# A change to a kernel

A Trainium2 kernel in raw Bass. Each change is traced through the code before it is run; then its result is given, and at the end why.

## The inputs

From the reference program:

~~~python
kernel_name = 'mk_decoder_preln_d1_seqx_r4_385c3f'
~~~

The reference program's inputs, by name, type and shape:

~~~text
x: float32 [8, 256, 512]
ctx_2048: float32 [8, 256, 512]
L0_attn_Wq: float32 [512, 512]
L0_attn_bq: float32 [512]
L0_attn_Wk: float32 [512, 512]
L0_attn_bk: float32 [512]
L0_attn_Wv: float32 [512, 512]
L0_attn_bv: float32 [512]
L0_attn_Wo: float32 [512, 512]
L0_attn_bo: float32 [512]
L0_xattn_ssm_kernel: float32 [32, 512]
L0_xattn_D: float32 [32]
L0_ffn_w_router: float32 [8, 512]
L0_ffn_w1: float32 [8, 352, 512]
L0_ffn_w2: float32 [8, 512, 352]
L0_ffn_w3: float32 [8, 352, 512]
~~~

## The kernel

This version passes the check below. Parts that the changes do not touch are left out, as marked.

~~~python
from contextlib import ExitStack
import concourse.bass as bass
from concourse import mybir
P = 128
B, S, E = 8, 256, 512
TILES = B * S // P
TB = S // P
EC = E // P
H, HD = 16, 32
HG = P // HD
MH, MD = 32, 8
DIAGS = MD // 2 + 1
PAIRS = DIAGS * MD
# ... lines 14 to 17 left out
NX, F = 8, 352
FC = (F + P - 1) // P
FLAST = F - (FC - 1) * P
TOPK = 2
SLOT_TILES = TILES * TOPK + NX - 1
SLOT_COLS = SLOT_TILES + SLOT_TILES % 2
ROUNDS = (SLOT_TILES - 1) // 4
EPS = 1e-5
KPAD = P - 1 + E
# ... lines 27 to 29 left out
I32 = mybir.dt.int32
# ... lines 31 to 35 left out
def decoder_block(nc, x, w_attn, b_qkv, b_o, ctx_rev, kern_pad, skip_d, w_router, w_up, w_gate,
                  w_down, out):
    ctx = ExitStack()
    with ctx:
        arena = (nc.sbuf_base + 63) // 64 * 64
        def at(name, shape, kb, dt=F32):
            return nc.alloc_sbuf_tensor_at(name, shape, dt, offset=arena + int(kb * KB))
        def sem(name):
            return ctx.enter_context(nc.semaphore(name))
        X = at("X", [P, TILES, E], 0)
        QX = at("QX", [P, EC, B * S], 32)
        ident = at("ident", [P, P], 200)
        mhalf = at("mhalf", [P, TB], 200.5)
        carrier = at("carrier", [P, 64], 200.75)
        carried = [0, 0]
        V_, Q_, K_, O_ = range(4)
        wraw = at("wraw", [P, 4, EC, E], 32)
        whi = at("whi", [P, 4, EC, E], 64, F32R)
        wlo = at("wlo", [P, 4, EC, E], 96, F32R)
        HI_AT = (1, 2, 3, 0)
        bias_tab = at("bias_tab", [P, H, S], 128)
        hn = at("hn", [P, TB, E], 144)
        hTh = at("hTh", [P, EC, S], 148, F32R)
        hTl = at("hTl", [P, EC, S], 152, F32R)
        qT, kT, oTh, oTl, v = [], [], [], [], []
        for n in range(2):
            qT.append(at(f"qT{n}", [P, H // HG, S], 156 + 8 * n))
            kT.append(at(f"kT{n}", [P, H // HG, S], 160 + 8 * n))
            oTh.append(at(f"oTh{n}", [P, EC, S], 156 + 8 * n, F32R))
            oTl.append(at(f"oTl{n}", [P, EC, S], 160 + 8 * n, F32R))
            v.append(at(f"v{n}", [P, TB, E], 172 + 4 * n))
        NE = 6
# ... lines 68 to 70 left out
        dist_i = at("dist_i", [P, S], 190, I32)
        bo_b = at("bo_b", [P, E], 198)
# ... lines 73 to 82 left out
        rs1 = at("rs1", [P, TB], 207.3125)
        ve2 = at("ve2", [P, TB], 207.375)
        rs2 = at("rs2", [P, TB], 207.4375)
        cx = at("cx", [P, EC * B, MH, MW], 72)
        NS = 4
        strip = at("strip", [P, NS, E], 120)
        KV = 4
        kv = at("kv", [P, KV, EC * B, PAIRS], 128)
        qe = at("qe", [P, 2, EC * B, MW], 64)
# ... lines 92 to 105 stand in the diff
        topx = at("topx", [P, TILES, 8], CB + 9.5)
        padded = at("padded", [P, 2 * TILES, NX], CB + 10, F32R)
        picked = padded[:, TILES:2 * TILES, :]
        hot = at("hot", [P, TOPK, TILES, NX], CB + 11)
        zsum = at("zsum", [P, TILES], 202)
        zrec = at("zrec", [P, TILES], 202.0625)
        psum2 = at("psum2", [P, TILES], 202.125)
        prec2 = at("prec2", [P, TILES], 202.1875)
        gate = at("gate", [P, TILES, TOPK], 202.25)
        idxf = at("idxf", [P, TOPK, TILES], 202.375)
        slotf = at("slotf", [P, TOPK, TILES], 202.5)
        slot = at("slot", [P, TOPK, TILES], 202.625, I32)
        sdiv = at("sdiv", [P, TOPK, TILES], 202.75, I32)
        smod = at("smod", [P, TOPK, TILES], 202.875, I32)
        sdivf = at("sdivf", [P, TOPK, TILES], 203)
        smodf = at("smodf", [P, TOPK, TILES], 203.125)
        cnt = at("cnt", [P, NX], 203.25)
        count = at("count", [P, NX], 203.28125)
        ntile = at("ntile", [P, NX], 203.3125)
        cumt = at("cumt", [P, NX], 203.34375)
# ... lines 126 to 131 stand in the diff
        dummy = at("dummy", [P, 1], 200.53125)
        padm = at("padm", [P, SLOT_COLS], 201)
        destf = at("destf", [P, SLOT_COLS], 201.25)
        dest = at("dest", [P, SLOT_COLS], 207.25, I32)
        iota16 = at("iota16", [P, TILES], 204.34375)
        iota_j = at("iota_j", [P, SLOT_COLS], 204.5)
        le8 = at("le8", [P, NX, NX], 204.75)
        st3 = at("st3", [P, 2, 6], 205)
        mv3 = at("mv3", [P, 2, 2], 205.0625)
# ... lines 141 to 144 left out
        tok_i = at("tok_i", [P, TILES], 205.3125, I32)
        iota_ji = at("iota_ji", [P, SLOT_COLS], 205.5, I32)
        wr = at("wr", [P, EC, NX], 205.75)
# ... lines 148 to 152 left out
        ones = at("ones", [P, P], 32, F32R)
        upper = at("upper", [P, P], 32.5, F32R)
        upper_f = at("upper_f", [P, P], 35)
        cmp = at("cmp", [P, SLOT_TILES * NX], 33)
        hot_p = at("hot_p", [P, TOPK * TILES, P], 35, F32R)
        hot_j = at("hot_j", [P, TOPK * TILES, SLOT_COLS], 51, F32R)
        hot_f = at("hot_f", [P, TOPK * TILES, SLOT_COLS], 56)
        HOT_TILES = 4
        HOT_PARTS = TILES // HOT_TILES
# ... lines 162 to 174 stand in the diff
        h3_t = h3_d.rearrange("(t p) e -> p t e", p=P)
        sum_t = sum_d.rearrange("(t p) e -> p t e", p=P)
        x_in0, x_in1, x_in = sem("x_in0"), sem("x_in1"), sem("x_in")
        w_in = [sem(f"w_in{m}") for m in range(4)]
        small_in = sem("small_in")
        wsplit_hi, wsplit_lo = sem("wsplit_hi"), sem("wsplit_lo")
        consts = sem("consts")
        tab_scaled, tab_ready = sem("tab_scaled"), sem("tab_ready")
        ln1 = {k: sem(f"ln1_{k}") for k in ("stats", "aggr", "var", "rstd", "out")}
# ... lines 184 to 195 left out
        strip_fixed, kv_ready, qe_ready = sem("strip_fixed"), sem("kv_ready"), sem("qe_ready")
        wrapped = sem("wrapped")
        y_full, y_read, mixed = sem("y_full"), sem("y_read"), sem("mixed")
        x2T_full, x2_ready = sem("x2T_full"), sem("x2_ready")
        ln3 = {k: sem(f"ln3_{k}") for k in ("stats", "aggr", "var", "rstd", "out")}
        h3_stored = [sem(f"h3_stored{r}") for r in range(NH)]
        h3T_full, h3T_ready = sem("h3T_full"), sem("h3T_ready")
        lgT_full, lgT_ready, logits_full = sem("lgT_full"), sem("lgT_ready"), sem("logits_full")
        tables = sem("tables")
# ... lines 205 to 214 stand in the diff
        down_full, yo_ready = sem("down_full"), sem("yo_ready")
        x2_stored, added, sent = sem("x2_stored"), sem("added"), sem("sent")
        dcol_ready, hot_g_ready = sem("dcol_ready"), sem("hot_g_ready")
        gates_full, gates_ready = sem("gates_full"), sem("gates_ready")
        block = ctx.enter_context(nc.Block())
        MISC = (0, 1)
        SB = (2, 3)
        PB = (4, 5)
        OB = (6, 7)
# ... lines 224 to 247 left out
        def run_turns(engine, turn):
            turn(0, 0, wo=False)
            with engine.Fori(0, (B - 4) // 2) as i:
# ... lines 251 to 259 left out
        def windows(a, dims, start=0):
            return bass.AP(tensor=a.tensor, offset=a.offset + start, ap=[list(a.ap[0])] + dims)
        def mixer_rows(h):
            q = QX[:, :, :].rearrange("p c (b h i) -> p (c b) h i", b=B, h=MH)
            return q[:, :, bass.ds(h, 1), :].squeeze(2)
# ... lines 265 to 267 left out
        def _(sp):
            sp.dma_start(X[:, 0:TB, :], x_t[:, 0:TB, :]).then_inc(x_in0, 16)
            for m in range(4):
                if m == O_:
                    sp.dma_start(X[:, TB:2 * TB, :], x_t[:, TB:2 * TB, :]).then_inc(x_in1, 16)
                sp.dma_start(wraw[:, m, :, :], w_attn[m]).then_inc(w_in[m], 16)
                if m == 0:
                    sp.dma_start(bqkv_c[:, :, :], b_qkv).then_inc(small_in, 16)
                    sp.dma_start(bo_b[:, :], b_o.partition_broadcast(P)).then_inc(small_in, 16)
                    sp.dma_start(d_b[:, :], skip_d.partition_broadcast(P)).then_inc(small_in, 16)
                    sp.dma_start(wr[:, :, :], w_router).then_inc(small_in, 16)
            sp.dma_start(X[:, 2 * TB:TILES, :], x_t[:, 2 * TB:TILES, :]).then_inc(x_in, 16)
            sp.wait_ge(q_ready, GROUPS * B)
            sp.wait_ge(k_ready, GROUPS * B)
            sp.dma_start(cx[:, :, :, :], ctx_rev).then_inc(cx_in, 16)
            def load_strip(h, r, first=False):
                if not first:
                    sp.wait_ge(y_full, h - NS + 1)
                src = kern_pad[bass.ds(h, 1), :]
                src = bass.AP(tensor=src.tensor, offset=src.offset, ap=[[1, P], [1, E]])
                sp.dma_start(strip[:, r, :], src).then_inc(strip_in[r], 16)
# ... lines 289 to 317 stand in the diff
            sp.wait_ge(sent, 16 * COPIES)
        @block.gpsimd
        def _(pool):
            pool.memset(ident[:, :], 0.0).then_inc(consts, 1)
            pool.memset(mhalf[:, :], -0.5).then_inc(consts, 1)
            pool.iota(dist_i[:, :], pattern=[[1, S]], base=-P, channel_multiplier=-1).then_inc(consts, 1)
            pool.wait_ge(consts, 3)
            pool.affine_select(out=ident[:, :], in_=ident[:, :], compare_op=ALU.not_equal, fill=1.0,
                               base=0, pattern=[[-1, P]], channel_multiplier=1).then_inc(consts, 1)
            pool.tensor_copy(dist[:, :], dist_i[:, :]).then_inc(consts, 1)
            def carry():
                carried[1] = (carried[1] + 1) % 16
                pool.tensor_tensor(carrier[:, 48 + carried[1]:49 + carried[1]], mhalf[:, 0:1], mhalf[:, 0:1], ALU.add)
# ... lines 331 to 333 left out
            def add_bo(b):
                pool.wait_ge(ln1["out"], TB * b + TB)
                xs = X[:, bass.ds(TB * b, TB), :]
                pool.tensor_tensor(xs, xs, bo_b[:, :].unsqueeze(1).to_broadcast([P, TB, E]),
# ... lines 338 to 373 left out
            pool.affine_select(out=anti[:, :], in_=anti[:, :], compare_op=ALU.not_equal, fill=1.0,
                               base=-(P - 1), pattern=[[1, P]], channel_multiplier=1).then_inc(consts, 1)
            pool.wait_ge(cx_in, 16)
            def products(h, r, free):
                if free:
                    pool.wait_ge(y_full, h - KV + 1)
                c = cx[:, :, bass.ds(h, 1), :].squeeze(2)
                pool.tensor_tensor(kv[:, r, :, :].rearrange("p n (d i) -> p n d i", d=DIAGS),
# ... lines 382 to 387 stand in the diff
                products(h, h, False)
# ... lines 389 to 394 stand in the diff
                pool.tensor_tensor(rs3[:, c:c + 1], ve3[:, c:c + 1], mhalf[:, 0:1], ALU.pow)\
                    .then_inc(ln3["rstd"], 1)
            pool.wait_ge(x2T_full, TILES)
            pool.memset(ones[:, :].bitcast(F32), 1.0).then_inc(tables, 1)
            pool.memset(upper_f[:, :], 1.0).then_inc(tables, 1)
            pool.memset(padded[:, 0:TILES, :].bitcast(F32), 0.0).then_inc(tables, 1)
            pool.wait_ge(tables, 11)
            pool.affine_select(out=upper_f[:, :], in_=upper_f[:, :], compare_op=ALU.is_gt, fill=0.0,
# ... lines 403 to 410 left out
            def gather(j, r, free):
                if free:
                    pool.wait_ge(xT_full, j - 3)
                pool.tensor_copy(gcol[:, r:r + 1], idx[:, bass.ds(j, 1)]).then_inc(gcol_ready, 1)
                pool.wait_ge(gcol_ready, j + 1)
                carry()
                pool.indirect_dma_start(
                    out=xg[:, r, :], out_offset=None, in_=h3_d[:, :],
                    in_offset=bass.IndirectOffsetOnAxis(ap=gcol[:, r:r + 1], axis=0),
                ).then_inc(gathered[r], 16)
# ... lines 421 to 427 stand in the diff
                pool.indirect_dma_start(
                    out=sum_d[:, :], out_offset=bass.IndirectOffsetOnAxis(ap=dcol[:, r:r + 1], axis=0),
                    in_=yo[:, r, :], in_offset=None, compute_op=ALU.add,
                ).then_inc(added, 16)
            for r in range(4):
                gather(r, r, False)
            for j in range(4, LAG + 4):
                gather(j, j % 4, True)
                if j >= LAG:
                    scatter(j - LAG, (j - LAG) % 4)
            with pool.Fori(0, (SLOT_TILES - LAG - 4) // 4) as i:
# ... lines 439 to 441 left out
            for j in range((SLOT_TILES - LAG) // 4 * 4, SLOT_TILES):
                if j + LAG < SLOT_TILES:
# ... lines 444 to 446 left out
        def _(act_e):
            def emptied(n, i, dst, signal, **kw):
                act_e.wait_ge(misc_full, n + 1)
                src = ps[:, MISC[i], :]
                if len(dst.shape) == 3:
                    src = src.rearrange("p (c q) -> p c q", c=EC)
                act_e.activation(dst, src, ACT.Copy).then_inc(signal, 1)
# ... lines 454 to 459 left out
            def x1T_out(b, n):
                for t in range(TB):
                    emptied(n + t, t, QX[:, :, bass.ds(S * b + P * t, P)], qx_ready)
            def k_out(n, g, par):
                act_e.wait_ge(misc_full, n + 2)
                act_e.activation(kT[par][:, g, :], ps[:, MISC[1], 0:S], ACT.Identity,
                                 bias=bqkv_c[:, 1, g:g + 1]).then_inc(k_ready, 1)
            def oT_hi(b, k, par):
                act_e.wait_ge(av_done, GROUPS * b + 2 * k + 2)
                for g in (2 * k, 2 * k + 1):
                    act_e.activation(oTh[par][:, g, :], ps[:, OB[k], S * (g % 2):S * (g % 2) + S],
                                     ACT.Identity, bias=bqkv_c[:, 2, g:g + 1]).then_inc(ot_hi, 1)
            def move_pT(b, h):
                act_e.wait_ge(pt_full, H * b + h + 1)
                act_e.activation(pT[:, h % NE, :], ps[:, PB[h % 2], 0:3 * P],
                                 ACT.Copy).then_inc(pt_act, 1)
            def exps(b, g):
                act_e.wait_ge(nm_ready, H // 2 * b + g + 1)
                for h in (2 * g, 2 * g + 1):
                    for t in range(TB):
                        s_t = sc[:, h % NE, P * t:P + 2 * P * t]
                        ins = act_e.activation(s_t, s_t, ACT.Exp, bias=nm[:, h, t:t + 1],
                                               accum_out=sums[:, h, t:t + 1])
                    ins.then_inc(p_ready, 1)
            def weights_hi(m):
                act_e.wait_ge(w_in[m], 16)
                act_e.activation(whi[:, HI_AT[m], :, :], wraw[:, m, :, :], ACT.Copy).then_inc(wsplit_hi, 1)
# ... lines 487 to 491 left out
            act_e.wait_ge(small_in, 16 * 4)
# ... lines 493 to 515 left out
                        hT_hi(u + pos["hT"])
                oT_hi(b, 1, par)
            run_turns(act_e, turn)
            x1T_out(B - 1, UNITS_END + TB)
            def widen(h, r, free):
                if free:
                    act_e.wait_ge(y_read, h - 1)
                q = mixer_rows(h)
                act_e.activation(qe[:, r % 2, :, 0:MD], q, ACT.Copy)
# ... lines 525 to 535 stand in the diff
                    act_e.wait_ge(logits_full, 4 * q - 4)
                act_e.activation(lgT[:, q % 2, :], ps[0:NX, 5 + q % 2, :], ACT.Copy).then_inc(lgT_ready, 1)
            for t in range(TILES):
                act_e.wait_ge(h3T_full, t + 1)
                if t >= 2:
                    act_e.wait_ge(lgT_full, t - 1)
                act_e.activation(h3T[:, t % 2, :, :], ps[:, 2 + t % 2, :].rearrange("p (c q) -> p c q", c=EC),
                                 ACT.Copy).then_inc(h3T_ready, 1)
                if t % 4 == 0 and t >= 4:
                    lgT_out(t // 4 - 1)
            lgT_out(TILES // 4 - 1)
            act_e.wait_ge(shifted, 1)
            act_e.activation(topx[:, :, :], topx[:, :, :], ACT.Exp).then_inc(numer, 1)
            def rows_T(j, r, free):
# ... lines 550 to 557 stand in the diff
                    act_e.wait_ge(gu_ready, j - 1)
                act_e.activation(act[:, r % 2, :], ps[:, 1, 0:F], ACT.Silu).then_inc(act_ready, 1)
            def rows_out(j, r, free):
                act_e.wait_ge(down_full, j + 1)
                if free:
                    act_e.wait_ge(added, 16 * (j - 3))
                act_e.activation(yo[:, r, :], ps[:, 4 + r % 2, :], ACT.Copy,
                                 scale=gslot[:, bass.ds(j, 1)]).then_inc(yo_ready, 1)
            rows_T(0, 0, False)
            for j in range(4):
                silu(j, j, j >= 2)
                rows_T(j + 1, (j + 1) % 4, j + 1 >= 2)
                if j == 1:
                    act_e.wait_ge(gates_ready, 1)
                if j >= 1:
                    rows_out(j - 1, j - 1, False)
            with act_e.Fori(1, ROUNDS) as i:
# ... lines 575 to 578 left out
            for j in range(4 * ROUNDS, SLOT_TILES):
                silu(j, j % 4, True)
                if j + 1 < SLOT_TILES:
                    rows_T(j + 1, (j + 1) % 4, True)
                rows_out(j - 1, (j - 1) % 4, True)
            rows_out(SLOT_TILES - 1, (SLOT_TILES - 1) % 4, True)
        @block.vector
        def _(dve):
            def carry():
                carried[0] = (carried[0] + 1) % 48
                dve.memset(carrier[:, carried[0]:carried[0] + 1], 0.0)
# ... lines 590 to 598 left out
            def layer_out(ln, src, dst, mv, rs, n):
                dve.wait_ge(ln["rstd"], n + 1)
                for t in range(TB):
                    dve.tensor_scalar(dst[:, t, :], src(t), mv[:, t, 0:1], rs[:, t:t + 1],
                                      ALU.subtract, ALU.mult).then_inc(ln["out"], 1)
            def x_tile(b):
                return lambda t: X[:, bass.ds(TB * b + t, 1), :].squeeze(1)
            def hT_lo(b):
                for t in range(TB):
                    dve.wait_ge(ht_hi, TB * b + t + 1)
                    cols = slice(P * t, P * t + P)
                    dve.tensor_tensor(hTl[:, :, cols], ps[:, MISC[t], :].rearrange("p (c q) -> p c q", c=EC),
                                      hTh[:, :, cols].bitcast(F32), ALU.subtract).then_inc(ht_lo, 1)
# ... lines 612 to 642 left out
            def oT_lo(b, k, par):
                dve.wait_ge(ot_hi, GROUPS * b + 2 * k + 2)
                for g in (2 * k, 2 * k + 1):
                    dve.scalar_tensor_tensor(out=oTl[par][:, g, :],
# ... lines 647 to 649 left out
                                             op0=ALU.add, op1=ALU.subtract).then_inc(ot_lo, 1)
            def add_attention(b, t, n):
                dve.wait_ge(xb_ready, b + 1)
                dve.wait_ge(misc_full, n + 1)
                xs = X[:, bass.ds(TB * b + t, 1), :].squeeze(1)
# ... lines 655 to 662 left out
            def weights_lo(m):
                dve.wait_ge(wsplit_hi, m + 1)
                dve.tensor_tensor(wlo[:, m, :, :], wraw[:, m, :, :], whi[:, HI_AT[m], :, :].bitcast(F32),
                                  ALU.subtract).then_inc(wsplit_lo, 1)
# ... lines 667 to 721 left out
            def prepare(h, r):
                dve.wait_ge(strip_in[r], 16 if isinstance(h, int) and h < NS else 4 * (h - r) + 16)
                dve.scalar_tensor_tensor(out=strip[:, r, 0:P], in0=anti[:, :],
                                         scalar=d_b[:, bass.ds(h, 1)], in1=strip[:, r, 0:P],
                                         op0=ALU.mult, op1=ALU.add).then_inc(strip_fixed, 1)
            def contract(h, r):
# ... lines 728 to 730 left out
                dims = [[MW, EC * B]]
                def grid(a, start, pitch, rows, width):
                    return a[:, :, start:start + rows * pitch]\
# ... lines 734 to 753 left out
            dve.wait_ge(qx_ready, TILES)
            for h in range(NS - 1):
                prepare(h, h)
            with dve.Fori(0, MH // NS - 1) as i:
                for r in range(NS):
                    prepare(NS * i + r + NS - 1, (r + NS - 1) % NS)
                    contract(NS * i + r, r)
            for h in range(MH - NS, MH):
                if h + NS - 1 < MH:
                    prepare(h + NS - 1, (h + NS - 1) % NS)
                contract(h, h % NS)
            def normalise(t):
                dve.wait_ge(ln3["rstd"], t + 1)
                if t >= NH:
                    dve.wait_ge(h3T_full, t - NH + 1)
                    dve.wait_ge(h3_stored[t % NH], 16 * (t // NH))
                dve.tensor_scalar(h3[:, t % NH, :], X[:, t, :], mv3[:, t % 2, 0:1],
                                  rs3[:, t % 2:t % 2 + 1], ALU.subtract, ALU.mult)\
                    .then_inc(ln3["out"], 1)
            for t in range(TILES):
                dve.wait_ge(x2T_full, t + 1)
                dve.tensor_tensor(X[:, t, :], ps[:, t % 2, :], X[:, t, :], ALU.add).then_inc(x2_ready, 1)
                if t >= 1:
                    normalise(t - 1)
# ... lines 778 to 791 left out
            dve.wait_ge(logits_full, TILES)
# ... lines 793 to 799 left out
            dve.tensor_tensor(topx[:, :, :], top[:, :, :], top[:, :, 0:1].to_broadcast([P, TILES, 8]),
                              ALU.subtract).then_inc(shifted, 1)
            step(dve.tensor_copy(idxf[:, :, :], topi[:, :, 0:TOPK].rearrange("p t k -> p k t")))
            for k in range(TOPK):
                ins = dve.tensor_tensor(hot[:, k, :, :], iota8[:, :].unsqueeze(1).to_broadcast([P, TILES, NX]),
                                        idxf[:, k, :].unsqueeze(2).to_broadcast([P, TILES, NX]),
# ... lines 806 to 813 left out
            step(dve.tensor_tensor(gate[:, :, :], topx[:, :, 0:TOPK],
                                   zrec[:, :].unsqueeze(2).to_broadcast([P, TILES, TOPK]), ALU.mult))
            step(dve.tensor_reduce(psum2[:, :], gate[:, :, :], AX.X, ALU.add))
            step(dve.reciprocal(prec2[:, :], psum2[:, :]))
            step(dve.tensor_tensor(gate[:, :, :], gate[:, :, :],
                                   prec2[:, :].unsqueeze(2).to_broadcast([P, TILES, TOPK]), ALU.mult))
# ... lines 820 to 826 left out
            step(dve.tensor_tensor(c3, count[:, :].unsqueeze(2).to_broadcast([P, NX, TILES]),
                                   iota16[:, :].unsqueeze(1).to_broadcast([P, NX, TILES]), ALU.is_gt))
            step(dve.tensor_reduce(ntile[:, :], c3, AX.X, ALU.add))
            c3 = cmp[:, 0:NX * NX].rearrange("p (e k) -> p e k", e=NX)
            step(dve.tensor_tensor(c3, ntile[:, :].unsqueeze(1).to_broadcast([P, NX, NX]), le8[:, :, :],
                                   ALU.mult))
            step(dve.tensor_reduce(cumt[:, :], c3, AX.X, ALU.add))
            step(dve.tensor_tensor(base[:, :], cumt[:, :], ntile[:, :], ALU.subtract))
            step(dve.scalar_tensor_tensor(out=ranks[:, :, :],
                                          in0=base[:, :].unsqueeze(1).to_broadcast([P, TILES, NX]),
# ... lines 837 to 843 left out
            step(dve.tensor_single_scalar(smod[:, :, :], slot[:, :, :], P - 1, ALU.bitwise_and))
            dve.tensor_copy(sdivf[:, :, :], sdiv[:, :, :])
            step(dve.tensor_copy(smodf[:, :, :], smod[:, :, :]))
            for k in range(TOPK):
                pairs = slice(TILES * k, TILES * k + TILES)
                step(dve.tensor_tensor(hot_f[:, pairs, :],
                                       iota_j[:, :].unsqueeze(1).to_broadcast([P, TILES, SLOT_COLS]),
                                       sdivf[:, k, :].unsqueeze(2).to_broadcast([P, TILES, SLOT_COLS]),
                                       ALU.is_equal))
                dve.tensor_tensor(hot_j[:, pairs, :], hot_f[:, pairs, :],
                                  tok[:, :].unsqueeze(2).to_broadcast([P, TILES, SLOT_COLS]), ALU.mult)
                for q in range(HOT_PARTS):
                    t = slice(HOT_TILES * q, HOT_TILES * q + HOT_TILES)
                    dve.tensor_tensor(hot_p[:, TILES * k + HOT_TILES * q:TILES * k + HOT_TILES * (q + 1), :],
                                      iota128[:, :].unsqueeze(1).to_broadcast([P, HOT_TILES, P]),
                                      smodf[:, k, t].unsqueeze(2).to_broadcast([P, HOT_TILES, P]),
                                      ALU.is_equal).then_inc(hot_ready, 1)
            c3 = cmp[:, :].rearrange("p (j e) -> p j e", e=NX)
            step(dve.tensor_tensor(c3, cumt[:, :].unsqueeze(1).to_broadcast([P, SLOT_TILES, NX]),
# ... lines 863 to 868 stand in the diff
                                          in1=ps[:, 7, 0:SLOT_COLS], op0=ALU.mult, op1=ALU.add))
            step(dve.tensor_scalar(dest[:, :], destf[:, :], -1.0, None, ALU.add))
            dve.tensor_single_scalar(idx[:, :], dest[:, :], B * S - 1, ALU.bitwise_and).then_inc(idx_ready, 1)
            step(dve.tensor_tensor(gsplit[:, 1, :, :], gate[:, :, :].rearrange("p t k -> p k t"),
                                   gsplit[:, 0, :, :].bitcast(F32), ALU.subtract))
            dve.wait_ge(x2_stored, 16 * TILES)
            for k in range(TOPK):
                pairs = slice(TILES * k, TILES * k + TILES)
                for i in range(2):
                    dve.tensor_tensor(hot_g[:, pairs, i, :], hot_f[:, pairs, :],
                                      gsplit[:, i, k, :].bitcast(F32).unsqueeze(2)
                                      .to_broadcast([P, TILES, SLOT_COLS]),
                                      ALU.mult).then_inc(hot_g_ready, 1)
# ... lines 882 to 887 stand in the diff
                    dve.wait_ge(down_full, j - 1)
                dve.tensor_copy(guT[:, r % 2, 0:FC - 1, :],
                                ps[:, 3, 0:(FC - 1) * P].rearrange("p (c q) -> p c q", q=P))
                dve.tensor_copy(guT[0:FLAST, r % 2, FC - 1, :], ps[0:FLAST, 3, (FC - 1) * P:FC * P])\
                    .then_inc(guT_ready, 1)
            def gated(j, r, free):
                dve.wait_ge(act_ready, j + 1)
                dve.wait_ge(gate_full, j + 1)
                if free:
# ... lines 897 to 913 stand in the diff
            def three_pass(dst, parts, n):
                for c in range(n):
                    for i in range(3):
                        lhs, rhs = parts(c, i)
                        mm = pe.matmul(dst, lhs, rhs, start=(c == 0 and i == 0),
                                       stop=(c == n - 1 and i == 2))
                return mm
            def w_of(i, m, c, cols=slice(0, E)):
                return wlo[:, m, c, cols] if i == 2 else whi[:, HI_AT[m], c, cols]
            def transposes(t):
                for c in range(EC):
                    mm = pe.transpose(ps[:, MISC[t], P * c:P * c + P], hn[:, t, P * c:P * c + P], ident[:, :])
                mm.then_inc(misc_full, 1)
            def rows_projection(hi, lo, m, t):
                three_pass(ps[:, MISC[t], :],
                           lambda c, i: ((hi, lo, hi)[i][:, c, P * t:P * t + P], w_of(i, m, c)), EC)\
# ... lines 930 to 934 left out
            def project_qk(b, g, emptied):
                for n, m in enumerate((Q_, K_)):
                    if isinstance(b, int) and b == 0 and g == 0:
# ... lines 938 to 940 left out
                    three_pass(ps[:, MISC[n], 0:S],
                               lambda c, i: (w_of(i, m, c, cols), (hTh, hTl, hTh)[i][:, c, :]), EC)\
# ... lines 943 to 951 left out
            def score(b, h, par, first):
# ... lines 953 to 956 left out
                if not (first and h < 2):
                    pe.wait_ge(s_read, H * b + h - 1)
                rows = slice(HD * (h % HG), HD * (h % HG) + HD)
                for t in range(TB):
                    mm = pe.matmul(ps[:, SB[h % 2], P * t:P + 2 * P * t], qT[par][rows, g, P * t:P * t + P],
                                   kT[par][rows, g, 0:P + P * t], start=True, stop=True)
                mm.then_inc(s_full, 1)
            def moved(b, h):
                pe.wait_ge(pt_act if pt_on_act(h) else pt_dve, pt_count(b, h, pt_on_act(h)))
            def probs_T(b, h):
# ... lines 967 to 969 left out
                for i in range(3):
                    mm = pe.transpose(ps[:, PB[h % 2], P * i:P * i + P], sc[:, h % NE, P * i:P * i + P],
                                      ident[:, :])
                mm.then_inc(pt_full, 1)
            def values(b, g, par):
# ... lines 975 to 978 left out
                for t in range(TB):
                    for h in range(HG * g, HG * g + HG):
                        o = ps[HD * (h % HG):HD * (h % HG) + HD, OB[h // HB], :]
                        q0 = S * (g % 2)
                        mm = pe.matmul(o[:, q0 + P * t:q0 + S], v[par][:, t, HD * h:HD * h + HD],
                                       pT[:, h % NE, 2 * P * t:2 * P + P * t], start=(t == 0),
                                       stop=(t == TB - 1))
                mm.then_inc(av_done, 1)
# ... lines 987 to 1042 left out
            def convolve(h, r, free):
# ... lines 1044 to 1047 left out
                for lo in range(EC):
                    for m in range(lo + 1):
                        mm = pe.matmul(convolved(r)[:, B * lo:B * lo + B, 0:PAIRS],
# ... lines 1051 to 1053 left out
                mm.then_inc(y_full, 1)
# ... lines 1055 to 1058 left out
            with pe.Fori(1, MH // KV) as i:
                for r in range(KV):
                    convolve(KV * i + r, r, True)
            pe.wait_ge(mixed, MH)
            def x2_T(t):
                if t >= 2:
                    pe.wait_ge(x2_ready, t - 1)
                for c in range(EC):
                    mm = pe.transpose(ps[:, t % 2, P * c:P * c + P], QX[:, c, P * t:P * t + P], ident[:, :])
                mm.then_inc(x2T_full, 1)
            def h3_T(t):
# ... lines 1070 to 1072 left out
                for c in range(EC):
                    mm = pe.transpose(ps[:, 2 + t % 2, P * c:P * c + P], h3[:, t % NH, P * c:P * c + P],
                                      ident[:, :])
                mm.then_inc(h3T_full, 1)
            def router(t):
# ... lines 1078 to 1081 left out
                for c in range(EC):
                    mm = pe.matmul(ps[0:NX, 5 + t // 4 % 2, q:q + P], wr[:, c, :], h3T[:, t % 2, c, :],
                                   start=(c == 0), stop=(c == EC - 1))
                mm.then_inc(lgT_full, 1)
            def logits_back(q):
                pe.wait_ge(lgT_ready, q + 1)
                for t in range(4 * q, 4 * q + 4):
                    pe.transpose(ps[:, 4, NX * t:NX * t + NX], lgT[:, q % 2, P * (t % 4):P * (t % 4) + P],
                                 ident[0:NX, 0:NX]).then_inc(logits_full, 1)
# ... lines 1091 to 1107 left out
            for n in range(TOPK * TILES):
                if n % HOT_TILES == 0:
                    pe.wait_ge(hot_ready, n // HOT_TILES + 1)
                mm = pe.matmul(ps[:, 7, 0:SLOT_COLS], hot_p[:, n, :], hot_j[:, n, :],
                               start=(n == 0), stop=(n == TOPK * TILES - 1))
            mm.then_inc(idx_full, 1)
            for n in range(TOPK * TILES):
                if n % TILES == 0:
                    pe.wait_ge(hot_g_ready, 2 * (n // TILES) + 2)
                mm = pe.matmul(ps[:, 6, 0:2 * SLOT_COLS], hot_p[:, n, :],
                               hot_g[:, n, :, :].rearrange("p i j -> p (i j)"),
# ... lines 1119 to 1138 stand in the diff
                if free:
                    pe.wait_ge(guT_ready, j)
                for c in range(FC):
                    k = P if c < FC - 1 else FLAST
# ... lines 1143 to 1150 stand in the diff
                for c in range(FC):
                    k = P if c < FC - 1 else FLAST
                    mm = pe.matmul(ps[:, 4 + r % 2, :], guT[0:k, r % 2, c, :],
# ... lines 1154 to 1172 stand in the diff
            with pe.Fori(1, ROUNDS) as i:
                for r in range(4):
                    expert_tile(4 * i + r, r)
# ... lines 1176 to 1182 stand in the diff
    import concourse.bacc as _bacc
    from concourse.bass_utils import run_bass_kernel_spmd as _run
    arrays = laid_out(inputs)
    nc = _bacc.Bacc("TRN2", target_bir_lowering=False, num_devices=1)
    args = [nc.dram_tensor(n, a.shape, mybir.dt.from_np(a.dtype), kind="ExternalInput").ap()
            for n, a in arrays.items()]
    out = nc.dram_tensor("out", (B, S, E), F32, kind="ExternalOutput").ap()
    decoder_block(nc, *args, out)
    r = _run(nc, [arrays], core_ids=[0])
    return r.results[0]["out"]
def laid_out(inputs):
# ... lines 1194 to 1203 left out
    c = g["ctx_2048"].transpose(2, 0, 1).reshape(EC, P, B, S)[:, ::-1]
    c = c.transpose(1, 0, 2, 3).reshape(P, EC * B, MH, MD)
    ctx_rev = np.concatenate([c, c[..., :MW - MD]], -1)
    kern = g["L0_xattn_ssm_kernel"]
    kern_pad = np.concatenate([np.zeros((MH, P - 1), kern.dtype), kern], 1)
    out = {
# ... lines 1210 to 1212 left out
        "w_up": experts(g["L0_ffn_w1"].transpose(0, 2, 1)),
        "w_gate": experts(g["L0_ffn_w3"].transpose(0, 2, 1)),
        "w_down": experts(g["L0_ffn_w2"].transpose(0, 2, 1)),
    }
    return {k: np.ascontiguousarray(a) for k, a in out.items()}
~~~

## The check

Each version is built for the chip and then run in the instruction-level simulator with its race detector on. The run must end, and the outputs must be finite and agree with the reference within bounds. A version can fail by a data race, a semaphore race, a deadlock, NaN or inf, wrong values, a read of memory that it has not written, or a refusal by the build. The simulator fills memory that was never written with NaN and refuses most reads of bytes that still belong to an earlier tile.

## Change 1, to the kernel above

~~~diff
--- before.py
+++ after.py
@@ -92,14 +92,17 @@
         terms = at("terms", [P, EC * B, TERMS], 148)
         anti = at("anti", [P, P], 201)
         d_b = at("d_b", [P, MH], 201.5)
-        wd = at("wd", [P, NX, FC, E], 64)
-        wg = at("wg", [P, NX, EC, F], 112)
-        wu = at("wu", [P, NX, EC, F], 156)
-        CB = 64
+        xraw = at("xraw", [P, 2, EC * F], 160)
+        xlo = at("xlo", [P, 2, EC * F], 160, F32R)
+        xhi = at("xhi", [P, 2, EC * F], 171, F32R)
+        NW = 4
+        whl = at("whl", [P, NW, 2, 2, EC * F], 64, F32R)
+        wd = at("wd", [P, NW, FC, E], 152)
+        CB = 176
         NH = 4
         h3 = at("h3", [P, NH, E], CB)
-        h3T = at("h3T", [P, 2, EC, P], 146)
-        lgT = at("lgT", [NX, 2, 4 * P], 150.5)
+        h3T = at("h3T", [P, 2, EC, P], CB + 12)
+        lgT = at("lgT", [NX, 2, 4 * P], CB + 16)
         logits = at("logits", [P, TILES, NX], CB + 8)
         top = at("top", [P, TILES, 8], CB + 8.5)
         topi = at("topi", [P, TILES, 8], CB + 9, U32)
@@ -126,6 +129,8 @@
         base = at("base", [P, NX], 203.375)
         eidf = at("eidf", [P, SLOT_TILES], 203.5)
         eid = at("eid", [P, SLOT_TILES], 203.75, I32)
+        cum_i = at("cum_i", [P, NX], 203.6875, I32)
+        place = at("place", [P, SLOT_TILES], 205.5, I32)
         idx = at("idx", [P, SLOT_COLS], 204, I32)
         tok = at("tok", [P, TILES], 204.25)
         iota8 = at("iota8", [P, NX], 204.3125)
@@ -162,13 +167,15 @@
         hot_g = at("hot_g", [P, TOPK * TILES, 2, SLOT_COLS], 19, F32R)
         NG = 4
         xg = at("xg", [P, NG, E], 0)
-        xgT = at("xgT", [P, 2, EC, P], 8)
-        act = at("act", [P, 2, F], 12)
-        gu = at("gu", [P, 2, F], 15)
-        guT = at("guT", [P, 2, FC, P], 18)
-        yo = at("yo", [P, 4, E], 21)
+        xgTh = at("xgTh", [P, 2, EC, P], 8, F32R)
+        xgTl = at("xgTl", [P, 2, EC, P], 12, F32R)
+        act = at("act", [P, 2, F], 16)
+        gu = at("gu", [P, 2, F], 19)
+        guT = at("guT", [P, 2, FC, P], 22)
+        yo = at("yo", [P, 4, E], 25)
         ps = ctx.enter_context(nc.psum_tensor("ps", [P, 8, 512], F32))
         h3_d = nc.dram_tensor("h3_rows", [B * S, E], F32, kind="Internal").ap()
+        split_d = nc.dram_tensor("split_weights", [P, NX, 2, 2, EC * F], F32, kind="Internal").ap()
         sum_d = nc.dram_tensor("sum_rows", [B * S + P, E], F32, kind="Internal").ap()
         x_t = x.rearrange("b (t p) e -> p (b t) e", p=P)
         out_rows = out.rearrange("b s e -> (b s) e")
@@ -205,10 +212,14 @@
         route, shifted, numer = sem("route"), sem("shifted"), sem("numer")
         picked_ready, ranks_full = sem("picked_ready"), sem("ranks_full")
         hot_ready, idx_full, idx_ready = sem("hot_ready"), sem("idx_full"), sem("idx_ready")
-        wx_in, wx_late = sem("wx_in"), sem("wx_late")
+        xraw_in = [sem("xraw_in0"), sem("xraw_in1")]
+        xhi_ready = [sem("xhi_ready0"), sem("xhi_ready1")]
+        xlo_ready = [sem("xlo_ready0"), sem("xlo_ready1")]
+        xsplit_stored = [sem("xsplit_stored0"), sem("xsplit_stored1")]
+        w_loaded = sem("w_loaded")
         gcol_ready = sem("gcol_ready")
         gathered = [sem(f"gathered{r}") for r in range(4)]
-        xT_full, xT_ready = sem("xT_full"), sem("xT_ready")
+        xT_full, xT_hi, xT_lo = sem("xT_full"), sem("xT_hi"), sem("xT_lo")
         up_full, gate_full = sem("up_full"), sem("gate_full")
         act_ready, gu_ready = sem("act_ready"), sem("gu_ready")
         guT_full, guT_ready = sem("guT_full"), sem("guT_ready")
@@ -289,29 +300,49 @@
             sp.wait_ge(x1_ready, TB * B)
             for h in range(NS):
                 load_strip(h, h, first=True)
+            def load_raw(e, m):
+                if not (isinstance(e, int) and e == 0):
+                    sp.wait_ge(xsplit_stored[m], 32 * e)
+                sp.dma_start(xraw[:, m, :].unsqueeze(1), (w_up, w_gate)[m][:, bass.ds(e, 1), :, :]
+                             .rearrange("p e c f -> p e (c f)")).then_inc(xraw_in[m], 16)
+            def store_split(e, m):
+                sp.wait_ge(xlo_ready[m], e + 1)
+                for i, part in enumerate((xhi, xlo)):
+                    sp.dma_start(split_d[:, bass.ds(e, 1), m, i, :], part[:, m, :].bitcast(F32).unsqueeze(1))\
+                        .then_inc(xsplit_stored[m], 16)
             sp.wait_ge(qx_ready, TILES)
+            for m in range(2):
+                load_raw(0, m)
             with sp.Fori(1, MH // NS) as i:
                 for r in range(NS):
                     load_strip(NS * i + r, r)
-                sp.dma_start(wu[:, bass.ds(i, 1), :, :], w_up[:, bass.ds(i, 1), :, :]).then_inc(wx_in, 16)
-            COPIES = 4
-            LATE = 2
+                    (store_split, load_raw)[r % 2](i - (r + 1) % 2, r // 2)
+            for m in range(2):
+                store_split(NX - 1, m)
+            def load_expert(e):
+                sp.dma_start(whl[:, e % NW, :, :, :].bitcast(F32), split_d[:, e, :, :, :]).then_inc(w_loaded, 16)
+                sp.dma_start(wd[:, e % NW, :, :], w_down[:, e, :, :]).then_inc(w_loaded, 16)
+            for m in range(2):
+                sp.wait_ge(xsplit_stored[m], 32 * NX)
             sp.wait_ge(mixed, MH)
-            sp.dma_start(wu[:, 0, :, :], w_up[:, 0, :, :]).then_inc(wx_in, 16)
             for t in range(TILES):
                 sp.wait_ge(ln3["out"], t + 1)
                 sp.dma_start(h3_t[:, t, :], h3[:, t % NH, :]).then_inc(h3_stored[t % NH], 16)
                 sp.dma_start(sum_t[:, t, :], X[:, t, :]).then_inc(x2_stored, 16)
-                if t % 4 == 3:
-                    sp.dma_start(wg[:, t // 4, :, :], w_gate[:, t // 4, :, :]).then_inc(wx_in, 16)
-            for e in range(LATE, NX):
-                sp.dma_start(wd[:, e, :, :], w_down[:, e, :, :]).then_inc(wx_in, 16)
-            sp.wait_ge(logits_full, TILES)
-            for e in range(TILES // 4, NX):
-                sp.dma_start(wg[:, e, :, :], w_gate[:, e, :, :]).then_inc(wx_in, 16)
+                if t % 5 == 0 and t < 5 * (NW - 1):
+                    if t:
+                        sp.wait_ge(w_loaded, 32 * (t // 5))
+                    load_expert(t // 5)
+            sp.wait_ge(w_loaded, 32 * (NW - 1))
+            load_expert(NW - 1)
             sp.wait_ge(idx_ready, 1)
-            sp.dma_start(wd[:, 0:LATE, :, :], w_down[:, 0:LATE, :, :]).then_inc(wx_late, 16)
+            for e in range(NW, NX):
+                before = sp.value_load(cum_i[0:1, e - NW:e - NW + 1], min_val=0, max_val=SLOT_TILES)
+                sp.wait_ge(yo_ready, before + 1)
+                sp.wait_ge(w_loaded, 32 * e)
+                load_expert(e)
             sp.wait_ge(added, 16 * SLOT_TILES)
+            COPIES = 4
             for n in range(COPIES):
                 rows = slice(B * S // COPIES * n, B * S // COPIES * (n + 1))
                 sp.dma_start(out_rows[rows, :], sum_d[rows, :]).then_inc(sent, 16)
@@ -382,6 +413,10 @@
                                    c[:, :, 0:MD].unsqueeze(2).to_broadcast([P, EC * B, DIAGS, MD]),
                                    windows(c, [[MW * MH, EC * B], [1, DIAGS], [1, MD]]),
                                    ALU.mult).then_inc(kv_ready, 1)
+            def low_parts(e, m):
+                pool.wait_ge(xhi_ready[m], e + 1)
+                pool.tensor_tensor(xlo[:, m, :], xraw[:, m, :], xhi[:, m, :].bitcast(F32),
+                                   ALU.subtract).then_inc(xlo_ready[m], 1)
             for h in range(KV):
                 if h == KV - 1:
                     pool.wait_ge(qx_ready, TILES)
@@ -389,6 +424,10 @@
             with pool.Fori(1, MH // KV) as i:
                 for r in range(KV):
                     products(KV * i + r, r, True)
+                    if r % 2 == 0:
+                        low_parts(i - 1, r // 2)
+            for m in range(2):
+                low_parts(NX - 1, m)
             for t in range(TILES):
                 c = t % 2
                 pool.wait_ge(ln3["var"], t + 1)
@@ -421,7 +460,7 @@
             def scatter(j, r):
                 pool.tensor_copy(dcol[:, r:r + 1], dest[:, bass.ds(j, 1)]).then_inc(dcol_ready, 1)
                 pool.wait_ge(dcol_ready, j + 1)
-                pool.wait_ge(yo_ready, j + 1)
+                pool.wait_ge(yo_ready, j + 2)
                 if not (isinstance(j, int) and j == 0):
                     pool.wait_ge(added, 16 * j)
                 carry()
@@ -525,11 +564,17 @@
                 act_e.activation(qe[:, r % 2, :, MD:MW], q[:, :, 0:MW - MD], ACT.Copy)\
                     .then_inc(qe_ready, 1)
             act_e.wait_ge(qx_ready, TILES)
-            for h in range(2):
-                widen(h, h, False)
-            with act_e.Fori(1, MH // 2) as i:
-                for r in range(2):
-                    widen(2 * i + r, r, True)
+            def high_parts(e, m):
+                act_e.wait_ge(xraw_in[m], 16 * e + 16)
+                act_e.activation(xhi[:, m, :], xraw[:, m, :], ACT.Copy).then_inc(xhi_ready[m], 1)
+            def widen_4(i, first=False):
+                for r in range(4):
+                    widen(4 * i + r, r, not (first and r < 2))
+                    if r >= 2:
+                        high_parts(i, r - 2)
+            widen_4(0, first=True)
+            with act_e.Fori(1, NX) as i:
+                widen_4(i)
             def lgT_out(q):
                 act_e.wait_ge(lgT_full, 4 * q + 4)
                 if q >= 2:
@@ -550,8 +595,8 @@
                 act_e.wait_ge(xT_full, j + 1)
                 if free:
                     act_e.wait_ge(gate_full, j - 1)
-                act_e.activation(xgT[:, r % 2, :, :], ps[:, 0, :].rearrange("p (c q) -> p c q", c=EC),
-                                 ACT.Copy).then_inc(xT_ready, 1)
+                act_e.activation(xgTh[:, r % 2, :, :], ps[:, 0, :].rearrange("p (c q) -> p c q", c=EC),
+                                 ACT.Copy).then_inc(xT_hi, 1)
             def silu(j, r, free):
                 act_e.wait_ge(up_full, j + 1)
                 if free:
@@ -863,6 +908,8 @@
                                    iota_j[:, 0:SLOT_TILES].unsqueeze(2).to_broadcast([P, SLOT_TILES, NX]), ALU.is_le))
             step(dve.tensor_reduce(eidf[:, :], c3, AX.X, ALU.add))
             step(dve.tensor_scalar(eid[:, :], eidf[:, :], float(NX - 1), None, ALU.min))
+            dve.tensor_single_scalar(place[:, :], eid[:, :], NW - 1, ALU.bitwise_and)
+            dve.tensor_copy(cum_i[:, :], cumt[:, :])
             dve.wait_ge(idx_full, 1)
             step(dve.tensor_scalar(padm[:, :], ps[:, 7, 0:SLOT_COLS], 0.0, None, ALU.is_equal))
             step(dve.scalar_tensor_tensor(out=destf[:, :], in0=padm[:, :], scalar=dummy[:, 0:1],
@@ -882,6 +929,12 @@
             dve.wait_ge(gates_full, 1)
             step(dve.tensor_copy(glo[:, :], ps[:, 6, SLOT_COLS:2 * SLOT_COLS]))
             dve.tensor_tensor(gslot[:, :], ps[:, 6, 0:SLOT_COLS], glo[:, :], ALU.add).then_inc(gates_ready, 1)
+            dve.wait_ge(gates_ready, 1)
+            dve.memset(carrier[:, 0:1], 0.0).then_inc(yo_ready, 1)
+            def rows_lo(j, r):
+                dve.wait_ge(xT_hi, j + 1)
+                dve.tensor_tensor(xgTl[:, r % 2, :, :], ps[:, 0, :].rearrange("p (c q) -> p c q", c=EC),
+                                  xgTh[:, r % 2, :, :].bitcast(F32), ALU.subtract).then_inc(xT_lo, 1)
             def rows_gu_T(j, r, free):
                 dve.wait_ge(guT_full, j + 1)
                 if free:
@@ -897,17 +950,22 @@
                     dve.wait_ge(guT_full, j - 1)
                 dve.tensor_tensor(gu[:, r % 2, :], ps[:, 2, 0:F], act[:, r % 2, :], ALU.mult)\
                     .then_inc(gu_ready, 1)
+            rows_lo(0, 0)
             for j in range(4):
                 if j >= 1:
                     rows_gu_T(j - 1, j - 1, j - 1 >= 2)
                 gated(j, j, j >= 2)
+                rows_lo(j + 1, (j + 1) % 4)
             with dve.Fori(1, ROUNDS) as i:
                 for r in range(4):
                     rows_gu_T(4 * i + r - 1, (r - 1) % 4, True)
                     gated(4 * i + r, r, True)
+                    rows_lo(4 * i + r + 1, (r + 1) % 4)
             for j in range(4 * ROUNDS, SLOT_TILES):
                 rows_gu_T(j - 1, (j - 1) % 4, True)
                 gated(j, j % 4, True)
+                if j + 1 < SLOT_TILES:
+                    rows_lo(j + 1, (j + 1) % 4)
             rows_gu_T(SLOT_TILES - 1, (SLOT_TILES - 1) % 4, True)
         @block.tensor
         def _(pe):
@@ -1119,20 +1177,21 @@
                                start=(n == 0), stop=(n == TOPK * TILES - 1))
             mm.then_inc(gates_full, 1)
             pe.wait_ge(idx_ready, 1)
-            pe.wait_ge(wx_in, 16 * (3 * NX - 2))
-            def expert(j):
-                return pe.value_load(eid[0:1, bass.ds(j, 1)], min_val=0, max_val=NX - 1)
+            def ring_place(j):
+                return pe.value_load(place[0:1, bass.ds(j, 1)], min_val=0, max_val=NW - 1)
             def rows_T(j, r, free):
                 pe.wait_ge(gathered[r], 4 * (j - r) + 16)
                 if free:
-                    pe.wait_ge(xT_ready, j)
+                    pe.wait_ge(xT_lo, j)
                 for c in range(EC):
                     mm = pe.transpose(ps[:, 0, P * c:P * c + P], xg[:, r, P * c:P * c + P], ident[:, :])
                 mm.then_inc(xT_full, 1)
-            def up(j, r, e, w, bank_w, full):
+            def up(r, e, m, bank_w, full):
                 for c in range(EC):
-                    mm = pe.matmul(ps[:, bank_w, 0:F], xgT[:, r % 2, c, :],
-                                   w[:, bass.ds(e, 1), c, :].squeeze(1), start=(c == 0), stop=(c == EC - 1))
+                    for i, (rows, part) in enumerate(((xgTh, 0), (xgTh, 1), (xgTl, 0))):
+                        mm = pe.matmul(ps[:, bank_w, 0:F], rows[:, r % 2, c, :],
+                                       whl[:, bass.ds(e, 1), m, part, F * c:F * c + F].squeeze(1),
+                                       start=(c == 0 and i == 0), stop=(c == EC - 1 and i == 2))
                 mm.then_inc(full, 1)
             def hidden_T(j, r, free):
                 pe.wait_ge(gu_ready, j + 1)
@@ -1143,8 +1202,6 @@
                     mm = pe.transpose(ps[0:k, 3, P * c:P * c + P], gu[:, r % 2, P * c:P * c + k], ident[:, :])
                 mm.then_inc(guT_full, 1)
             def down(j, r, e, free):
-                if isinstance(j, int) and j == 0:
-                    pe.wait_ge(wx_late, 16)
                 pe.wait_ge(guT_ready, j + 1)
                 if free:
                     pe.wait_ge(yo_ready, j - 1)
@@ -1154,19 +1211,21 @@
                                    wd[0:k, bass.ds(e, 1), c, :].squeeze(1), start=(c == 0), stop=(c == FC - 1))
                 mm.then_inc(down_full, 1)
             def expert_tile(j, r, first=False, last=False):
-                e = expert(j)
-                pe.wait_ge(xT_ready, j + 1)
+                e = pe.value_load(eid[0:1, bass.ds(j, 1)], min_val=0, max_val=NX - 1)
+                pe.wait_ge(w_loaded, 32 * e + 32)
+                e = ring_place(j)
+                pe.wait_ge(xT_lo, j + 1)
                 if not first:
                     pe.wait_ge(act_ready, j)
-                up(j, r, e, wu, 1, up_full)
+                up(r, e, 0, 1, up_full)
                 if not first:
                     hidden_T(j - 1, (r - 1) % 4, not (isinstance(j, int) and j == 1))
                     pe.wait_ge(gu_ready, j)
-                up(j, r, e, wg, 2, gate_full)
+                up(r, e, 1, 2, gate_full)
                 if not last:
                     rows_T(j + 1, (r + 1) % 4, True)
                 if not first:
-                    down(j - 1, (r - 1) % 4, expert(j - 1), not (isinstance(j, int) and j <= 2))
+                    down(j - 1, (r - 1) % 4, ring_place(j - 1), not (isinstance(j, int) and j <= 2))
             rows_T(0, 0, False)
             for j in range(4):
                 expert_tile(j, j, first=(j == 0))
@@ -1176,7 +1235,7 @@
             for j in range(4 * ROUNDS, SLOT_TILES):
                 expert_tile(j, j % 4, last=(j == SLOT_TILES - 1))
             hidden_T(SLOT_TILES - 1, (SLOT_TILES - 1) % 4, True)
-            down(SLOT_TILES - 1, (SLOT_TILES - 1) % 4, expert(SLOT_TILES - 1), True)
+            down(SLOT_TILES - 1, (SLOT_TILES - 1) % 4, ring_place(SLOT_TILES - 1), True)
         return nc
 def kernel(**inputs):
     import numpy as _np
~~~

### Trace

**Step 1. The diff, hunk by hunk.**
- Layout: resident `wd`/`wg`/`wu` go. New are `xraw`, `xlo` (same bytes), `xhi`, a four-place ring `whl` and `wd`, and `CB` moves from 64 to 176, which moves `h3` and the routing tables; `h3T` and `lgT` go to `CB + 12` and `CB + 16`.
- Small tables: `cum_i` and `place` are added.
- Expert phase: `xgT` splits into `xgTh`/`xgTl`; `act`, `gu`, `guT`, `yo` shift; DRAM `split_d` is new.
- Semaphores: `xraw_in`, `xhi_ready`, `xlo_ready`, `xsplit_stored`, `w_loaded`, `xT_hi`, `xT_lo` replace `wx_in`, `wx_late`, `xT_ready`.
- SP: `load_raw`/`store_split` inside the mixer loop, then ring loads, then reloads paced by `yo_ready`.
- Pool: `low_parts`; `scatter` waits `j + 2`.
- ACT: `widen_4` with `high_parts`; `rows_T` writes `xgTh`.
- DVE: `place`, `cum_i`, an extra `yo_ready` increment, `rows_lo`.
- PE: three-pass `up`, ring place, `w_loaded` wait, `xT_lo` waits.

**Step 2. Byte ranges (KiB per partition).**
EC·F = 1408 elements, which is 5.5 KiB. `xraw`/`xlo` take 160 to 171. `xhi` takes 171 to 182, with part m=1 at 176.5 to 182. `whl` is 16 × 5.5 = 88, so 64 to 152. `wd` is 4 × 6 = 24, so 152 to 176. `h3` is 4 × 2 = 8, so 176 to 184. `logits` through `hot` fill 184 to 188, `h3T` 188 to 192, `lgT` 192 to 196.
Two overlaps need ordering: `wd` with `xraw`/`xhi`, and `h3` with `xhi`. `TERMS` is left out, so the end of `terms` against 160 cannot be formed.

**Step 3. Does the split pipeline run through?**
For i=1, SP does strip 4, `store_split(0, 0)`, strip 5, `load_raw(1, 0)`, strip 6, `store_split(0, 1)`, strip 7, `load_raw(1, 1)`. The first store waits for `xlo_ready[0]` ≥ 1, from `low_parts(0, 0)` after `products(4)`, which needs `y_full` ≥ 1. It also needs `high_parts(0, 0)`, after `widen(2)`, which needs `y_read` ≥ 1; that read follows `prepare(3)`, and strip 3 was loaded before the loop. No cycle.
For i=7, `high_parts(7, 0)` follows `widen(30)` and wants `load_raw(7, 0)`, issued after strip 29 (`y_full` ≥ 26) and the 224 count on `xsplit_stored[0]`. That also proceeds. `high_parts(7, m)` in ACT's last trip and, after the loops, `low_parts(7, m)` and `store_split(7, m)` match.

**Step 4. Reuse of `xraw` and `xhi` within the pipeline.**
`load_raw(e, m)` waits `sp.wait_ge(xsplit_stored[m], 32 * e)`. Both stores of every earlier expert have incremented by then and nothing later is in flight on that semaphore, so the full count is exact. ACT writes `xhi` only after `xraw_in[m]` reaches 16e + 16, which follows that wait. Inside the loop the buffers are guarded.

**Step 5. Who guards `wd` and `whl` against earlier tenants?**
SP waits `xsplit_stored[m]` at 32·NX = 256, then `mixed` at 32, before `load_expert(0)`. The stores that read `xhi` and `xlo` are therefore complete before SP loads `wd`. `whl` covers `qe`, `cx`, `strip`, `kv` and the start of `terms`, whose uses end with the last mix. That overlap is ordered.

**Step 6. Who guards `h3` against the stores of `xhi`?**
The writer of `h3` is DVE: `dve.tensor_scalar(h3[:, t % NH, :], X[:, t, :], ...)`. At t=0 it writes 176 to 178. The last `store_split(7, 1)` reads `xhi[:, 1, :]` at 176.5 to 182 by DMA. The common bytes are 176.5 to 178, and t=1 and t=2 reach further into it.
The waits of `normalise(0)` are `ln3["rstd"]` ≥ 1; the `h3T_full` and `h3_stored` waits apply only for t ≥ 4. `rstd` comes from Pool after `low_parts(7, 1)` in Pool's program. This shows at most that Pool read `xhi` and raised `xlo_ready[1]` to 8. That value only permits SP to issue the DMA; it does not show that the DMA has read its source.
The other path is `x2T_full`, from PE after `mixed` ≥ 32. `mixed` follows strips, convolutions and contractions; the last strip, 31, is issued before `store_split(7, m)`.
`xsplit_stored` is waited on only by SP, in `load_raw` and in the loop before `mixed`. SP's next increments, `h3_stored`, `x2_stored` and `w_loaded`, come after `ln3["out"]` or on loads that DVE's first normalise does not wait for. Left-out lines are unchanged and cannot name `xsplit_stored`, a new semaphore.
The Trainium skill's DMA page says that the ordering available is the completion semaphore. No such wait lies between this DMA read and the DVE write, so the two accesses are unordered.

**Step 7. Was this range safe in the earlier layout?**
There `h3` sat at 64 to 72 over `qe`, whose readers end before `mixed`. Moving `CB` to 176 and placing `xhi` to 182 brings in a DMA reader whose completion DVE never learns of. If the write lands early, the stored high part of `w_gate` for expert 7 is damaged too.

**Step 8. The extra `yo_ready` increment.**
DVE adds 1 after `gates_ready`, so the count is outputs plus 1. `scatter` was raised to `j + 2`. `down` still has `pe.wait_ge(yo_ready, j - 1)`, now one output looser: is bank 4 + r%2 written while ACT reads it?
`down(j)` runs in `expert_tile(j + 1)` after `act_ready` ≥ j + 1, that is after `silu(j)`. ACT's order puts `rows_out(j - 2)` before `silu(j)`, and the PSUM page calls the ScalarE queue strict FIFO. The last `down(30)` follows `gu_ready` 31, hence `silu(30)`, after `rows_out(28)`. The bank is guarded by that chain.
ACT's first increment needs `down_full`, hence `guT_ready` from DVE after its memset, so the two incrementers are ordered.

**Step 9. Ring reload.**
For e=4 SP reads `cum_i[0]`, waits `yo_ready` ≥ before + 1, then `w_loaded` ≥ 128. Outputs 0 to before−1 imply that all `up` and `down` reads of expert 0 finished. `cum_i` and `place` precede `idx_ready` on DVE, with waited steps between. PE waits `32 * e + 32`; loads are serialised by 32-steps, so the count is exact.

**Step 10. Split rows and operands.**
`rows_lo` reads bank 0 after `xT_hi`, and PE rewrites bank 0 only after `xT_lo` ≥ j; ACT and DVE are thereby kept apart there. `xgTh`/`xgTl` are F32R, as is `whl`, filled through `.bitcast(F32)`, so the DMA does not cast. The operands of Pool's `low_parts` are all in SBUF.

**Step 11. Weighing.**
One fault stands: DVE's `h3` writes against the DMA read of `xhi[:, 1, :]` in `store_split(7, 1)`. It may be harmless in timing, since mixing and layer-norm work lies between, but no semaphore orders it, and the race detector is on. It is met at the first normalise, before the expert phase. The forecast is a data race in SBUF.

Verdict before the run: it fails with a data race (chance of passing: 9 in 100).

### Result

The version failed with a data race.

~~~text
RaceCondition: Single-core race (core 0)
WRITE(h3_101) without proper synchronization with prior op READ(xhi_98) that updates xsplit_stored0 to 240, but this WRITE only waited on xsplit_stored0 >= 224. The prior op is SDMA packets on HWDGE queue of SP (qSPDynamicHW) engines 0,1,2,3,4,5,6,7,8,9,10,11,12,13,14,15 (#88 on engine 0).
Prior Instruction I-275 :  SP DMACopy wait:S[xlo_ready0]>=8 out=[dt.float32@split_weights_set+39424:[[45056, 128], [1, 1408]]] in=[dt.float32@xhi_98_set:[[2816, 128], [1, 1408]]] queue=qSPDynamicHW mode=Copy oob_is_err=True cce_op=AluOpType.bypass single_packet=False ant_dge_precooked=True  update:S[xsplit_stored0]+=16
Current Instruction I-3512 : DVE TensorScalarPtr wait:S[ln3_rstd]>=1 out=[dt.float32@h3_101_set:[[2048, 128], [1, 512]]] in=[dt.float32@X_49_set:[[8192, 128], [1, 512]], dt.float32@mv3_142_set:[[4, 128], [1, 1]], dt.float32@rs3_144_set:[[2, 128], [1, 1]]] op0=AluOpType.subtract reverse0=False op1=AluOpType.mult reverse1=False apply_transpose=False is_tensor_scalar_addr=False is_scalar_tensor_tensor=False is_tensor_tensor_scan=False negate_second_output=False  update:S[ln3_out]++1
~~~

## Trying a fix

Step 6 found it. The write is `normalise(0)`, holding only `ln3["rstd"]` >= 1; the named read is part m=0 (`xsplit_stored0` 240, 224 known), sharing 176 to 176.5 KiB. Part m=1 is equally open, so the patch has DVE await both full counts, 256.

~~~diff
--- before.py
+++ after.py
@@ -808,4 +808,6 @@
                     prepare(h + NS - 1, (h + NS - 1) % NS)
                 contract(h, h % NS)
+            for m in range(2):
+                dve.wait_ge(xsplit_stored[m], 32 * NX)
             def normalise(t):
                 dve.wait_ge(ln3["rstd"], t + 1)
~~~

Each count of 256 includes every store of `xhi` and `xlo`, so all four `h3` rows are written after those reads. The last stores need ACT, Pool and the finished mixer, none of which waits for a later DVE step, so no cycle appears. The remaining risk is a fault hidden in the ring reloads or the expert phase, not yet reached; the counts there look sound, so a pass is likely. Chance of passing: 83 in 100.

The patched version passed the check.

The pass confirms that the two waits order the `h3` writes after the split stores, and the check met no fault behind them in the ring reloads or the expert phase on these inputs; the patched version was not run on a chip. The patch cures the fault and keeps the whole change. It also holds DVE's first `X` additions, which need no such order; mending inside `normalise` at `t == 0` would spare them. The run did not test either wait alone. Two sentences of the try are too wide: the count of 256 on `xsplit_stored0` does not include the last stores of part 1, and the last stores need the mixer only as far as the `y_read` ≥ 30 of `widen(31)`, not the finished mixer; the conclusion that no cycle appears still holds. The ring counts are sound only for inputs like these: with tiles for expert 0 and none for experts 1 to 3, the first tile `j` of expert 4 would wait for a load that waits for output `j - 1`, whose `down(j - 1)` PE issues after that wait, so the kernel would deadlock.

## Why change 1 failed

The deciding rule is the one on the Trainium skill's DMA page: the ordering that a kernel author has is the completion semaphore, and of its values only the full count shows that the transfer is done. Before the change, `h3` lay on bytes that `whi` and then `qe` had used, and no printed DMA reads either of them, so the mixer's compute semaphores were enough. On a chip an early write would corrupt expert 7's stored high weights; nothing in the code forbids it, though whether timing ever realises it is not run.

The trace in hindsight. Step 6 decided it, although it picked `store_split(7, 1)` and the message names part 0.

Step 11 is false in "One fault stands: DVE's `h3` writes against the DMA read of `xhi[:, 1, :]`": part 0 also overlaps, at 176 to 176.5, and is reported first.

Step 8 is false in "The last `down(30)` follows `gu_ready` 31, hence `silu(30)`, after `rows_out(28)`": `SLOT_TILES` is 16 × 2 + 7 = 39, so these are 38, 39, 38 and 36. Its guard still holds.

Step 7 is false in "whose completion DVE never learns of": SP waits for 256 before it issues the first `h3` store, so the `h3_stored` wait in `normalise(4)` carries that completion to DVE, but only after the unordered writes of slots 0 to 2.

Step 2 left the end of `terms` open because `TERMS` is not printed. The patched version keeps that layout, and its pass raises no fault there. Step 2 is false in "Two overlaps need ordering": `place` also lies on `iota_ji` at 205.5, `xraw` and `xhi` lie on the attention buffers `kT`, `qT1` and `v`, and `whl` lies on the mixer buffers that step 5 names. The pass raises no fault at these either.

To carry over. When a buffer that a compute engine writes is placed on bytes that a DMA store issued from SP reads as its source, compute every part's end and check that the new writer is ordered after the store's full completion, by its own wait or through a chain of waits; a compute engine's signal that allowed the store to be issued is not enough.
